# A change to a kernel

A Trainium2 kernel in raw Bass. Each change is traced through the code before it is run; then its result is given, and at the end why.

## The inputs

From the reference program:

~~~python
kernel_name = 'mk_vit_tower_d1_tok_img256_r4_2e78d6'
~~~

The reference program's inputs, by name, type and shape:

~~~text
x: float32 [4, 64, 64, 64]
L0_tok_qkv_w: float32 [192, 64]
L0_tok_qkv_b: float32 [192]
L0_tok_proj_w: float32 [64, 64]
L0_tok_proj_b: float32 [64]
L0_attn_norm_w: float32 [64]
L0_attn_in_proj_w: float32 [256, 64]
L0_attn_conv_w: float32 [128, 1, 4]
L0_attn_conv_b: float32 [128]
L0_attn_A_log: float32 [128, 16]
L0_attn_projB_w: float32 [16, 128]
L0_attn_projC_w: float32 [16, 128]
L0_attn_projDelta_w: float32 [128, 128]
L0_attn_projDelta_b: float32 [128]
L0_attn_D: float32 [128]
L0_attn_out_proj_w: float32 [64, 128]
L0_ffn_router_w1: float32 [64, 32]
L0_ffn_router_b1: float32 [32]
L0_ffn_router_w2: float32 [32, 6]
L0_ffn_router_b2: float32 [6]
L0_ffn_expert_w1: float32 [6, 64, 64]
L0_ffn_expert_b1: float32 [6, 64]
L0_ffn_expert_w2: float32 [6, 64, 64]
L0_ffn_expert_b2: float32 [6, 64]
L0_ffn_expert_w3: float32 [6, 64, 64]
L0_ffn_expert_b3: float32 [6, 64]
~~~

## The kernel

This version passes the check below. Parts that the changes do not touch are left out, as marked.

~~~python
from contextlib import ExitStack
import numpy as np
import concourse.bass as bass
from concourse import mybir
F32 = mybir.dt.float32
F32R = mybir.dt.float32r
ALU = mybir.AluOpType
ACT = mybir.ActivationFunctionType
X_AXIS = mybir.AxisListType.X
B, IMG, C = 4, 64, 64
HEADS, HD, WIN = 8, 8, 8
L = IMG * IMG
CH = 1024
NCH = B * L // CH
PER_IMAGE = L // CH
BAND = 512
NW = IMG // WIN
# ... lines 18 to 20 left out
E, EP, RH = 6, 3, 32
LN_EPS = 1e-5
RMS_EPS = 1.1920929e-07
SCALE = HD ** -0.5
KEPT = [("ident", 128), ("wq", 128), ("wq2", 128), ("wk", 128), ("wk2", 128), ("wv", 128), ("bias_qk", 4),
        ("cos", 64), ("sin", 64), ("wp", 128), ("conv_b", 1), ("delta_b", 1),
# ... lines 27 to 36 stand in the diff
    for name, n in plan:
        out[name] = (at, at + n)
        at += n
    return out, at
# ... lines 41 to 46 stand in the diff
A_USES += [(f"T{_w}", 1) for _w in range(NW)] + [("oT", 0), ("proj", 1)]
# ... lines 48 to 57 stand in the diff
class Signal:
    def __init__(self, sem, per):
        self.sem, self.per = sem, per
    def at(self, chunk, k):
        value = chunk * self.per + k
        return max(value, 0) if isinstance(value, int) else value
class Use:
    def __init__(self, bank, filled, drained, index):
        self.bank, self.index = bank, index
        self.fills, self.drains = filled, drained
        self.filled, self.drained = filled.sem, drained.sem
    def opens(self, chunk):
        return self.drains.at(chunk, self.index)
    def full(self, chunk):
        return self.fills.at(chunk, self.index + 1)
    def empty(self, chunk):
        return self.drains.at(chunk, self.index + 1)
def tower(nc, x, packed, select, out):
    with ExitStack() as ctx:
        def sb(name, shape, dt=F32):
            return ctx.enter_context(nc.sbuf_tensor(name, shape, dt))
        def sem(name):
            return ctx.enter_context(nc.semaphore(name))
        def sig(name, per):
            return Signal(sem(name), per)
        psum = [ctx.enter_context(nc.psum_tensor(f"bank{i}", [128, 512], F32)) for i in range(8)]
        decay_ps, b_ps, y_ps = psum[0:2], psum[2], psum[3]
        def bank_uses(stage, uses, first):
            count = [sum(b == bank for _, b in uses) for bank in range(max(b for _, b in uses) + 1)]
            signals = [(Signal(sem(f"{stage}_filled{b}"), n), Signal(sem(f"{stage}_drained{b}"), n))
                       for b, n in enumerate(count)]
            return {name: Use(psum[first + b], *signals[b], [n for n, x in uses if x == b].index(name))
                    for name, b in uses}
# ... lines 91 to 101 stand in the diff
        a_neg = sb("a_neg", [128, NU])
        h_bias = sb("h_bias", [128, C])
        rw2_2 = sb("rw2_2", [2 * RH, 2 * E])
        rb1_2 = sb("rb1_2", [2 * RH, 1])
        xin = sb("xin", [128, 8, C])
        xT = sb("xT", [128, NW * 64])
        rot = sb("rot", [128, 4, 512])
        q_diag = sb("q_diag", [128, NW, 128])
# ... lines 110 to 115 stand in the diff
        att = sb("att", [128, NW, C])
        attT = xT
        hid = sb("hid", [128, NW, C])
        cen = sb("cen", [128, NW, C])
        sq = sb("sq", [128, NW, C])
# ... lines 121 to 131 left out
        hc = sb("hc", [128, 8, BAND])
        state = sb("state", [128, NU])
        y_gated = sb("y_gated", [128, NW, 2, 64])
        h1 = sb("h1", [128, NW, C])
        fcen = sb("fcen", [128, NW, C])
        fsq = sb("fsq", [128, NW, C])
        fn = fsq
        st_f = sb("st_f", [128, 20, NW])
        rt = sb("rt", [128, 14, NW, E])
# ... lines 141 to 154 stand in the diff
            lo2, hi2 = lo + a, hi if b is None else lo + b
            if lo >= N_KEPT:
                return once[:, lo2 - N_KEPT:hi2 - N_KEPT]
            return wts[:, lo2:hi2]
        def rows(name, n, a=0, b=None):
            return col(name, a, b)[0:n]
        loaded, staged, placed = sem("loaded"), sem("staged"), sem("placed")
# ... lines 162 to 167 stand in the diff
        ln1_dve = sig("ln1_dve", 16)
        ln1_act = sig("ln1_act", 5)
        ln1_pool = sig("ln1_pool", 4)
        tail_kept = sig("tail_kept", 1)
# ... lines 172 to 189 left out
        route_dve = sig("route_dve", 25)
# ... lines 191 to 193 left out
        def past(k):
            return not isinstance(k, int) or k >= 0
# ... lines 196 to 198 left out
        def has(k):
            return not isinstance(k, int) or 0 <= k < NCH
# ... lines 201 to 215 left out
        def _(sp):
# ... lines 217 to 234 left out
            def heads(k, first, last):
                if first == 0:
                    sp.wait_ge(roped.sem, roped.at(k, 1))
                for i in range(first, last):
                    half, h = i // HEADS, i % HEADS
# ... lines 240 to 242 left out
            def queries(k):
                sp.wait_ge(roped.sem, roped.at(k, 2))
# ... lines 245 to 248 left out
            def keep(k, which):
                dram, src, done = ((delta_dram, delta, 3), (xdel_dram, xdel, 4))[which]
                sp.wait_ge(soft_pool.sem, soft_pool.at(k, done))
                sp.dma_start(dram[bass.ts(k, DI), :], src[:, :]).then_inc(kept.sem, 16)
            def store(k, first, last):
                if first == 0:
                    sp.wait_ge(F["out"].drained, F["out"].empty(k))
                for i in range(first, last):
                    par, r = i // WIN, i % WIN
                    dst = out[bass.ts(k * 2 + par, WIN), :, :].rearrange("i (w j) h -> i j w h", w=NW)
                    sp.dma_start(dst[r], res[8 * i:8 * i + 8, :, :]).then_inc(stored.sem, 16)
            def body(c, odd):
                for n in range(SLOTS):
                    far = ahead(c, n, 5)
                    if far:
                        spread_delta(*far)
# ... lines 265 to 272 stand in the diff
                        if 16 <= n < 21:
                            heads(c + 3, 3 * (n - 16), 16 if n == 20 else 3 * (n - 15))
                        if n == 21:
                            queries(c + 3)
                    if has(c + 1):
                        if n == 20:
                            keep(c + 1, 0)
                        if n == 22:
                            keep(c + 1, 1)
# ... lines 282 to 299 stand in the diff
        def _(pe):
            ident = col("ident")
            def turn(to, src, unit, waits):
# ... lines 303 to 305 left out
            def spread_b(k, q, h):
# ... lines 307 to 310 left out
                pe.matmul(b_ps[:, :], col("wb"), xz[:, q, h, :], start=True, stop=True).then_inc(b_full.sem, 1)
            def collect(k, q, quad):
# ... lines 313 to 317 left out
                for g in range(4):
                    n = 4 * quad + g
                    pe.wait_ge(weighted.sem, weighted.at(k, n + 1))
                    last = pe.matmul(y_ps[32 * g:32 * g + 32, :], col("y_sel", 32 * i, 32 * i + 32), hc[:, n % 8, :],
                                     start=False, stop=True, skip_group_check=True)
                last.then_inc(y_quads.sem, 1)
            def fill(use, k):
                if use.index or past(k - 1):
                    pe.wait_ge(use.drained, use.opens(k))
            def attend(k, s):
                if s == 0:
# ... lines 329 to 331 left out
                    for i in range(8):
                        half, at = i // 4, 128 * (i % 4)
# ... lines 334 to 342 left out
                for v in range(2):
                    if s == 5 + v:
                        use = A[f"v{v}"]
                        fill(use, k)
                        for i in range(4):
                            w = 4 * v + i
                            for half in range(2):
                                last = pe.matmul(use.bank[64 * half:64 * half + 64, 128 * i:128 * i + 128],
# ... lines 351 to 358 left out
                if s == 30:
# ... lines 360 to 362 left out
                    for i in range(4):
                        last = pe.transpose(use.bank[:, 128 * i:128 * i + 128], att[:, 2 * i:2 * i + 2, :], ident)
                    last.then_inc(use.filled, 1)
                if s == 31:
                    use = A["proj"]
                    fill(use, k)
                    pe.wait_ge(A["oT"].drained, A["oT"].empty(k))
                    for i in range(4):
                        last = pe.matmul(use.bank[:, 128 * i:128 * i + 128], attT[:, 128 * i:128 * i + 128], col("wp"),
                                         start=True, stop=True)
                    last.then_inc(use.filled, 1)
# ... lines 374 to 378 left out
                pe.matmul(use.bank[:, :], q_diag[:, w, :], k_heads[:, w, :, :], start=True, stop=True)\
                  .then_inc(use.filled, 1)
# ... lines 381 to 395 stand in the diff
                    pe.wait_ge(A["v1"].drained, A["v1"].empty(k))
                    pe.wait_ge(A["v0"].drained, A["v0"].empty(k))
                pe.wait_ge(A[f"T{w}"].drained, A[f"T{w}"].empty(k))
                use = A[f"P{w}"]
                fill(use, k)
                for hp in range(4):
                    for par in range(2):
                        last = pe.matmul(use.bank[64 * par:64 * par + 64, 18 * hp:18 * hp + 18],
                                         probsT[:, w % 2, 128 * hp + 64 * par:128 * hp + 64 * par + 64],
                                         v_diag[:, w, 4 * par + hp, :], start=True, stop=True)
                last.then_inc(use.filled, 1)
            def prepare(k, q, n):
                for s, i2 in ((4, 0), (5, 1)):
                    if n == s:
# ... lines 410 to 412 left out
                        for i in range(4):
                            last = turn(use.bank[0:64, 128 * i:128 * i + 128], xn[:, 4 * i2 + i, :], ident, i == 0)
                        last.then_inc(use.filled, 1)
                for h in range(2):
# ... lines 417 to 424 left out
                    if n == 8 + h:
                        use = Bk[f"z{h}"]
                        fill(use, k)
                        pe.matmul(use.bank[:, :], z_w[:, :], xnT[:, 2 + at:2 + at + BAND], start=True, stop=True)\
                          .then_inc(use.filled, 1)
# ... lines 430 to 436 stand in the diff
                fill(use, k)
                pe.matmul(use.bank[:, :], col(wt), xz[:, q, h, :], start=True, stop=True).then_inc(use.filled, 1)
            def second(k, q, n):
                if n == 2:
                    if past(k - 2):
# ... lines 442 to 448 stand in the diff
                    for w in range(NW):
                        last = pe.matmul(use.bank[:, C * w:C * w + C], y_gated[:, w, :, :], col("w_out"),
                                         start=True, stop=True)
                    last.then_inc(use.filled, 1)
                if n == 12:
                    use = F["fT"]
                    fill(use, k)
                    pe.wait_ge(ln2_pool.sem, ln2_pool.at(k, 2))
                    for i in range(4):
                        last = pe.transpose(use.bank[:, 128 * i:128 * i + 128], fn[:, 2 * i:2 * i + 2, :], ident)
                    last.then_inc(use.filled, 1)
                if n == 13:
# ... lines 461 to 467 stand in the diff
                    for i in range(4):
# ... lines 469 to 571 stand in the diff
        def _(act):
            def tables(name):
                act.preload_act_table_set(name)
            def copy(out_, in_):
                return act.activation(out_, in_, ACT.Copy)
# ... lines 577 to 583 left out
            def values_out(k, s):
                if s in AT["P"]:
                    w = AT["P"].index(s)
                    use = A[f"P{w}"]
                    act.wait_ge(use.filled, use.full(k))
                    if w == 0 and past(k - 1):
                        act.wait_ge(att_ready.sem, att_ready.at(k - 1, 1))
                    copy(pv[:, w, :, :], use.bank[:, 0:72].rearrange("p (h c) -> p h c", h=HEADS)).then_inc(use.drained, 1)
            def attend(k, s):
                if s == 0:
                    use = A["xT"]
                    act.wait_ge(use.filled, use.full(k))
                    copy(xT[:, :].rearrange("p (w i j) -> p w i j", w=NW, i=WIN),
                         use.bank[:, :].rearrange("p (i w j) -> p w i j", w=NW, i=WIN)).then_inc(use.drained, 1)
                for v in range(2):
                    if s == 5 + v:
                        use = A[f"v{v}"]
                        act.wait_ge(use.filled, use.full(k))
                        for half in range(2):
                            p = slice(64 * half, 64 * half + 64)
                            last = copy(v_diag[p, 4 * v:4 * v + 4, :, 9 * half:9 * half + 8],
# ... lines 605 to 628 left out
            def prepare(k, q, n):
                for s, i2 in ((4, 0), (5, 1)):
                    if n == s:
# ... lines 632 to 635 left out
                        for par in range(2):
                            for half in range(2):
                                at = 2 + half + BAND * par
                                dst = xnT[64 * half:64 * half + 64, at:at + BAND].rearrange(
                                    "p (i w j) -> p w i j", i=8, w=8)[:, 4 * i2:4 * i2 + 4, :, :]
                                src = use.bank[0:64, :].rearrange("p (w a i j) -> p w a i j", w=4, a=2, i=8)[:, :, par, :, :]
                                last = copy(dst, src)
                        last.then_inc(use.drained, 1)
                for h in range(2):
# ... lines 645 to 651 left out
                    if n == 8 + h:
                        use = Bk[f"z{h}"]
                        act.wait_ge(use.filled, use.full(k))
                        copy(xz[:, q, 2 + h, :], use.bank[:, :]).then_inc(use.drained, 1)
                if n == 10:
                    tables("silu_and_others")
                    act.wait_ge(Bk["z1"].drained, Bk["z1"].empty(k))
                    act.activation(xz[:, q, :, :], xz[:, q, :, :], ACT.Silu).then_inc(silu_ready.sem, 1)
                    tables("natural_log_exp_and_others")
                for h in range(2):
                    if n == 11 + h:
                        use = Bk[f"d{h}"]
                        at = slice(BAND * h, BAND * h + BAND)
                        act.wait_ge(use.filled, use.full(k))
# ... lines 666 to 668 left out
                        act.activation(delta[:, at], use.bank[:, :], ACT.Relu, bias=col("delta_b"))
                        act.activation(ex_d[:, at], use.bank[:, :], ACT.Abs, bias=col("delta_b")).then_inc(use.drained, 1)
                if n == 13:
                    act.wait_ge(Bk["d1"].drained, Bk["d1"].empty(k))
# ... lines 673 to 679 stand in the diff
                    rep(k, "c1", 1)
            def rep(k, name, h):
                use = Bk[name]
                act.wait_ge(use.filled, use.full(k))
                if past(k - 1):
                    act.wait_ge(weighted.sem, weighted.at(k - 1, NU * h + NU))
                copy(c_rep[:, BAND * h:BAND * h + BAND], use.bank[:, :]).then_inc(use.drained, 1)
            def experts(k, n):
                if n == 6:
                    act.wait_ge(ln2_pool.sem, ln2_pool.at(k, 1))
                    act.activation(fsq[:, :, :], fcen[:, :, :], ACT.Square).then_inc(ln2_act.sem, 1)
                if n == 9:
                    inv_root(k, st_f, ln2_dve, (4, 3), ln2_act, (2, 4))
                if n == 12:
                    use = F["fT"]
                    act.wait_ge(use.filled, use.full(k))
                    copy(fT[:, :], use.bank[:, :]).then_inc(use.drained, 1)
                if n == 13:
# ... lines 698 to 704 stand in the diff
                if n == 18:
                    act.wait_ge(route_dve.sem, route_dve.at(k, 14))
                    act.activation(st_f[:, 14, :], st_f[:, 13, :], ACT.Exp).then_inc(route_act.sem, 1)
                if 24 <= n < 24 + 2 * EP:
                    i = n - 24
                    use = W[f"wb_{PAIRED[i]}"]
                    act.wait_ge(use.filled, use.full(k))
# ... lines 712 to 734 stand in the diff
                    if has(k):
                        values_out(k, s)
                    far = ahead(c, n, 2)
                    if far:
# ... lines 739 to 765 stand in the diff
            def refine(k, st, done, at, v, r0, dst, tmp):
                dve.tensor_tensor(st[:, tmp, :], st[:, r0, :], st[:, r0, :], ALU.mult).then_inc(done.sem, 1)
# ... lines 768 to 773 left out
                dve.tensor_tensor(st[:, dst, :], st[:, tmp, :], st[:, r0, :], ALU.mult).then_inc(done.sem, 1)
# ... lines 775 to 860 left out
                    dve.tensor_scalar(xnT[:, 0:3], xnT[:, CH:CH + 3], col("keep")[:, bass.ds(k, 1)], None, ALU.mult)\
# ... lines 862 to 867 left out
            def experts(k, q, n):
                st, done = st_f, ln2_dve
                if n == 5:
                    use = F["mo"]
                    dve.wait_ge(use.filled, use.full(k))
                    dve.wait_ge(ln1_pool.sem, ln1_pool.at(k, 4))
                    dve.tensor_tensor(h1[:, :, :], use.bank[:, :].rearrange("p (w h) -> p w h", w=NW), h_ln[:, q, :, :], ALU.add)\
                       .then_inc(use.drained, 1)
                    dve.wait_ge(F["mo"].drained, F["mo"].empty(k))
                    dve.tensor_reduce(st[:, 0, :], h1[:, :, :], X_AXIS, ALU.add).then_inc(done.sem, 1)
                    dve.wait_ge(done.sem, done.at(k, 1))
                    dve.tensor_scalar(st[:, 1, :], st[:, 0, :], 1.0 / C, None, ALU.mult).then_inc(done.sem, 1)
                if n == 8:
                    dve.wait_ge(ln2_act.sem, ln2_act.at(k, 1))
                    dve.tensor_reduce(st[:, 2, :], fsq[:, :, :], X_AXIS, ALU.add).then_inc(done.sem, 1)
                    dve.wait_ge(done.sem, done.at(k, 3))
                    dve.tensor_scalar(st[:, 3, :], st[:, 2, :], 1.0 / C, LN_EPS, ALU.mult, ALU.add).then_inc(done.sem, 1)
                if n == 10:
                    dve.wait_ge(ln2_act.sem, ln2_act.at(k, 3))
# ... lines 887 to 893 stand in the diff
                        dve.wait_ge(stored.sem, stored.at(k - 1, 256))
                    dve.tensor_tensor(res[:, :, :], use.bank[:, :].rearrange("p (w h) -> p w h", w=NW), h1[:, :, :],
                                      ALU.add).then_inc(use.drained, 1)
            def route(k, n):
# ... lines 898 to 903 left out
                if n == 15:
                    use = F["lg"]
                    dve.wait_ge(use.filled, use.full(k))
                    dve.tensor_tensor(rt[:, 0, :, :], use.bank[:, 0:NW * E].rearrange("p (w e) -> p w e", w=NW), rb2, ALU.add)\
                       .then_inc(use.drained, 1)
                    dve.wait_ge(F["lg"].drained, F["lg"].empty(k))
# ... lines 910 to 949 left out
                if n == 19:
# ... lines 951 to 960 left out
                    dve.tensor_copy(w_parts[:, :, 0, :], rt[:, 13, :, :]).then_inc(done.sem, 1)
# ... lines 962 to 964 left out
            def body(c, odd):
                for n in range(SLOTS):
# ... lines 967 to 974 left out
                            feed(*near)
                    if has(c - 1) and n == 2:
# ... lines 977 to 984 stand in the diff
                        attend(k, s)
                    if has(c + 2):
                        normalize(c + 2, n)
# ... lines 988 to 1011 stand in the diff
            def center(k, src, mean, dst, done):
                pool.tensor_tensor(dst[:, :, :], src[:, :, :], mean.unsqueeze(2).to_broadcast([128, NW, C]),
                                   ALU.subtract).then_inc(done.sem, 1)
            def scale(k, src, r, dst, done):
                pool.tensor_tensor(dst[:, :, :], src[:, :, :], r.unsqueeze(2).to_broadcast([128, NW, C]),
                                   ALU.mult).then_inc(done.sem, 1)
            def weigh(k, n):
                h, g = n // NU, group(n)
                pool.wait_ge(scanned.sem, scanned.at(k, n + 1))
                if n % NU == 0:
                    pool.wait_ge(Bk[f"c{h}"].drained, Bk[f"c{h}"].empty(k))
# ... lines 1023 to 1028 left out
                else:
                    pool.tensor_tensor(state[:, g:g + 1], hs[:, n % 4, BAND - 1:BAND],
                                       col("keep")[:, bass.ds(k + 1, 1)], ALU.mult).then_inc(stated.sem, 1)
# ... lines 1032 to 1073 left out
            def experts(k, n):
                if n == 5:
                    pool.wait_ge(ln2_dve.sem, ln2_dve.at(k, 2))
                    center(k, h1, st_f[:, 1, :], fcen, ln2_pool)
                if n == 11:
                    pool.wait_ge(ln2_dve.sem, ln2_dve.at(k, 8))
                    pool.wait_ge(ln2_pool.sem, ln2_pool.at(k, 1))
                    scale(k, fcen, st_f[:, 6, :], fn, ln2_pool)
                if 25 <= n < 25 + 2 * EP:
                    i = n - 25
                    j = PAIRED[i]
                    pool.wait_ge(W[f"wb_{j}"].drained, W[f"wb_{j}"].empty(k))
                    pool.tensor_tensor(ew[:, j, :], ew[:, j, :], wb[:, i % 2, :], ALU.mult).then_inc(weighed.sem, 1)
            def body(c, odd):
                for n in range(SLOTS):
# ... lines 1089 to 1091 left out
                    if has(c - 1):
                        experts(c - 1, n)
                    if has(k):
                        attend(k, s)
                    if has(c + 2):
# ... lines 1097 to 1113 stand in the diff
    s = np.zeros((128, N_SELECT), np.float32)
    def put(name, a, row=0, at=0):
        lo = COL[name][0] + at
        w[row:row + a.shape[0], lo:lo + a.shape[1]] = a
# ... lines 1118 to 1121 left out
    parts = [qkv[0:C], qkv[0:C][swap], qkv[C:2 * C], qkv[C:2 * C][swap]]
    biases = [qb[0:C], qb[0:C][swap], qb[C:2 * C], qb[C:2 * C][swap]]
    for half in range(2):
        at = 64 * half
# ... lines 1126 to 1146 left out
    for half in range(2):
# ... lines 1148 to 1184 left out
        for part in range(2):
# ... lines 1186 to 1195 left out
    packed, select = pack(v)
# ... lines 1197 to 1203 left out
~~~

## The check

Each version is built for the chip and then run in the instruction-level simulator with its race detector on. The run must end, and the outputs must be finite and agree with the reference within bounds. A version can fail by a data race, a semaphore race, a deadlock, NaN or inf, wrong values, a read of memory that it has not written, or a refusal by the build. The simulator fills memory that was never written with NaN and refuses most reads of bytes that still belong to an earlier tile.

## Change 1, to the kernel above

~~~diff
--- before.py
+++ after.py
@@ -27,10 +27,11 @@
         ("wdelta", 128), ("wb", 128), ("wc", 128), ("y_sel", 128),
         ("w_out", 64), ("rw1", 2 * RH), ("rb2", E), ("rev", E),
         ("ew1", 2 * EP * 128), ("eb1", EP), ("ew2", EP * 128), ("eb2", EP), ("ew3", EP * C),
-        ("eb3", NW * C), ("keep", NCH + 1)]
+        ("keep", NCH + 1)]
 ONCE = [("bv_rep", 128), ("wp_row", 64), ("normw", 1), ("conv_in", 128), ("conv_tap", 256), ("z_in", 128),
         ("d_skip", 1), ("a_log", NU), ("rb1", 1), ("rw2", E), ("headmask", 8)]
-PACKED = KEPT + ONCE
+APART = [("eb3", NW * C)]
+PACKED = KEPT + ONCE + APART
 SELECT = [("unit_sel", 8 * 128), ("w_sel", EP * 128)]
 def columns(plan):
     at, out = 0, {}
@@ -41,6 +42,7 @@
 COL, N_PACKED = columns(PACKED)
 SEL, N_SELECT = columns(SELECT)
 N_KEPT = sum(n for _, n in KEPT)
+N_ONCE = sum(n for _, n in ONCE)
 A_USES = [("xT", 0), ("k", 1), ("k2", 0), ("q", 1), ("q2", 0), ("v0", 0), ("v1", 1), ("S0", 0), ("S1", 0)]
 for _w in range(NW):
     A_USES += [(f"P{_w}", 0)] + ([(f"S{_w + 2}", 0)] if _w + 2 < NW else [])
@@ -48,10 +50,13 @@
 B_USES = [(n, 0) for n in ("n0", "n1", "conv0", "conv1", "z0", "z1", "d0", "d1", "c0", "c1")]
 PAIRED = (0, 3, 1, 4, 2, 5)
 W_USES = [(f"wb_{_j}", 0) for _j in PAIRED]
-EXPERTS_AT = {(16, False): "h2_0", (16, True): "h1_3", (17, False): "h2_3", (18, False): "h1_1", (19, False): "h2_1",
-              (20, False): "h1_4", (21, False): "h2_4", (21, True): "wT_0", (22, False): "h1_2", (22, True): "wT_1",
-              (23, False): "h2_2", (24, False): "h1_5", (25, False): "h2_5"}
-F_USES = [(n, 0) for n in ("mo", "fT", "r", "h1_0", "lg", *EXPERTS_AT.values(), "outT", "out")]
+G_USES = [(f"{_n}_{_e}", 0) for _e in range(EP) for _n in ("h1", "h2")]
+F_USES = [(n, 0) for n in ("mo", "fT", "r", "h1_0", "lg", "h2_0", "h1_1", "h2_1", "h1_2", "h2_2", "wT", "outT", "out")]
+LAYERS_PE = {(13, True): "h1_0", (16, False): "h2_0", (17, False): "h1_1", (18, True): "h2_1", (19, True): "h1_2",
+             (20, True): "h2_2"}
+LAYERS_ACT = {(14, False): ("h1_0", 0), (14, True): ("h1_0", 1), (16, True): ("h2_0", 0), (17, False): ("h2_0", 1),
+              (17, True): ("h1_1", 0), (18, False): ("h1_1", 1), (19, False): ("h2_1", 0), (19, True): ("h2_1", 1),
+              (20, False): ("h1_2", 0), (20, True): ("h1_2", 1), (21, False): ("h2_2", 0), (21, True): ("h2_2", 1)}
 SLOTS = 2 * NU
 AT = {"S": [9 + 2 * _w for _w in range(NW)], "max": [11 + 2 * _w for _w in range(NW)],
       "T": [12 + 2 * _w for _w in range(NW)], "P": [13 + 2 * _w for _w in range(NW)]}
@@ -91,11 +96,13 @@
         A = bank_uses("a", A_USES, 4)
         Bk = bank_uses("b", B_USES, 6)
         W = bank_uses("w", W_USES, 6)
+        G = bank_uses("g", G_USES, 6)
         F = bank_uses("f", F_USES, 7)
         delta_dram = nc.dram_tensor("delta_rows", (NCH * DI, CH), F32).ap()
         xdel_dram = nc.dram_tensor("xdel_rows", (NCH * DI, CH), F32).ap()
         wts = sb("wts", [128, N_KEPT])
-        w_sel = sb("w_sel", [2 * E, EP, 128], F32R)
+        w_sel = sb("w_sel", [4 * E, 2 * EP, 128], F32R)
+        ident_r = sb("ident_r", [128, 128], F32R)
         conv_w = sb("conv_w", [128, 2, 128])
         z_w = sb("z_w", [128, 128])
         d_diag = sb("d_diag", [128, 128])
@@ -110,6 +117,7 @@
         k_heads = sb("k_heads", [128, NW, HEADS, 64])
         v_diag = sb("v_diag", [128, NW, 8, 18])
         neg_max = sb("neg_max", [128, 2, HEADS])
+        shift = sb("shift", [128, 2, HEADS, 64], F32R)
         probsT = sb("probsT", [128, 2, 512])
         pv = sb("pv", [128, NW, HEADS, HD + 1])
         rec = sb("rec", [128, NW, HEADS])
@@ -141,14 +149,16 @@
         w_parts = sb("w_parts", [128, NW, 2, E], F32R)
         fT = sb("fT", [128, 512])
         rh = sb("rh", [2 * RH, 512])
-        wT = sb("wT", [2 * E, 2, 512], F32R)
-        eb3_2 = sb("eb3_2", [2 * E, C])
+        wT = sb("wT", [4 * E, 512], F32R)
+        eb3_2 = sb("eb3_2", [4 * E, 2, C])
+        ew3_x = sb("ew3_x", [128, EP * C])
+        eb2_x = sb("eb2_x", [128, EP])
         outT = sb("outT", [128, 512])
         e1 = sb("e1", [128, 2, 512])
         wb = e1
         ew = sb("ew", [128, 2 * EP, 512])
         res = sb("res", [128, NW, C])
-        staging = hc[:, 0, :]
+        staging = hc[:, 0:2, :].rearrange("p a b -> p (a b)")
         once = hc[:, 3:5, :].rearrange("p a b -> p (a b)")
         def col(name, a=0, b=None):
             lo, hi = COL[name]
@@ -162,6 +172,7 @@
         setup_pe, setup_act, setup_dve, setup_pool = sem("setup_pe"), sem("setup_act"), sem("setup_dve"), sem("setup_pool")
         x_in = sig("x_in", 16)
         roped = sig("roped", 2)
+        shift_ready = sig("shift_ready", NW)
         heads_in = sig("heads_in", 18 * 16)
         rec_ready = sig("rec_ready", 1)
         att_ready = sig("att_ready", 1)
@@ -265,8 +276,8 @@
                     far = ahead(c, n, 6)
                     if far:
                         spread_xdel(*far)
-                    if has(c - 2) and 2 <= n < 6:
-                        store(c - 2, 4 * (n - 2), 4 * (n - 1))
+                    if has(c - 2) and 4 <= n < 8:
+                        store(c - 2, 4 * (n - 4), 4 * (n - 3))
                     if has(c + 3):
                         if n == 8:
                             load(c + 3)
@@ -282,18 +293,32 @@
             lo, hi = COL["rw2"]
             bias = COL["rb1"][0]
             sp.dma_start(wts[:, :], packed[:, 0:N_KEPT]).then_inc(loaded, 16)
-            sp.dma_start(once[:, 0:N_PACKED - N_KEPT], packed[:, N_KEPT:N_PACKED]).then_inc(loaded, 16)
+            sp.dma_start(once[:, 0:N_ONCE], packed[:, N_KEPT:N_KEPT + N_ONCE]).then_inc(loaded, 16)
             at = SEL["w_sel"][0]
-            sp.dma_start(staging[0:2 * E, 0:EP * 128], select[0:2 * E, at:at + EP * 128]).then_inc(staged, 16)
+            src = select[0:2 * E, at:at + EP * 128]
+            sp.wait_ge(setup_pool, 1)
+            sp.dma_start(staging[0:2 * E, 0:EP * 128], src).then_inc(staged, 16)
+            dst = staging[2 * E:4 * E, EP * 128:2 * EP * 128].rearrange("p (e h c) -> p e h c", e=EP, h=2)
+            src = src.rearrange("p (e h c) -> p e h c", e=EP, h=2)
+            for half in range(2):
+                sp.dma_start(dst[:, :, half, :], src[:, :, 1 - half, :]).then_inc(staged, 16)
             for half in range(2):
                 p = slice(RH * half, RH * half + RH)
                 sp.dma_start(rb1_2[p, :], packed[0:RH, bias:bias + 1], allow_slow_non_contiguous=True).then_inc(placed, 16)
-            sp.wait_ge(setup_dve, 1)
+            sp.wait_ge(setup_dve, 2)
             for half in range(2):
                 p = slice(RH * half, RH * half + RH)
                 sp.dma_start(rw2_2[p, E * half:E * half + E], packed[0:RH, lo:hi]).then_inc(placed, 16)
                 b3 = COL["eb3"][0]
-                sp.dma_start(eb3_2[E * half:E * half + E, :], packed[0:E, b3:b3 + C]).then_inc(placed, 16)
+                for part in range(2):
+                    at = E * (2 * half + part)
+                    sp.dma_start(eb3_2[at:at + E, half, :], packed[0:E, b3:b3 + C]).then_inc(placed, 16)
+                p, other = slice(64 * half, 64 * half + 64), slice(64 - 64 * half, 128 - 64 * half)
+                lo, hi = COL["ew3"]
+                sp.dma_start(ew3_x[p, :], packed[other, lo:hi]).then_inc(placed, 16)
+                lo, hi = COL["eb2"]
+                sp.dma_start(eb2_x[p, :], packed[other, lo:hi], allow_slow_non_contiguous=True).then_inc(placed, 16)
+                lo, hi = COL["rw2"]
             run(sp, body)
             sp.wait_ge(stored.sem, stored.at(NCH - 1, 256))
         @block.tensor
@@ -381,15 +406,12 @@
             def turned(k, w):
                 use = A[f"T{w}"]
                 fill(use, k)
-                pe.wait_ge(A[f"S{w}"].drained, A[f"S{w}"].empty(k))
+                pe.wait_ge(shift_ready.sem, shift_ready.at(k, w + 1))
                 for hp in range(4):
                     at = slice(128 * hp, 128 * hp + 128)
                     pe.matmul(use.bank[:, at], k_heads[:, w, 2 * hp:2 * hp + 2, :], q_diag[:, w, :], start=True, stop=True)
-                    for half in range(2):
-                        h = 2 * hp + half
-                        last = pe.matmul(use.bank[64 * half:64 * half + 64, at],
-                                         neg_max[:, w % 2, h:h + 1].to_broadcast([128, 64]), ident,
-                                         start=False, stop=True, skip_group_check=True)
+                    last = pe.matmul(use.bank[:, at], shift[:, w % 2, 2 * hp:2 * hp + 2, :], ident_r[:, :],
+                                     start=False, stop=True, skip_group_check=True)
                 last.then_inc(use.filled, 1)
             def values(k, w):
                 if w == 0:
@@ -430,7 +452,9 @@
                     if n == 11 + h:
                         pe.wait_ge(silu_ready.sem, silu_ready.at(k, 1))
                         from_x(k, q, f"d{h}", "wdelta", h)
-                if n == 19:
+                if n == 22:
+                    if past(k - 2):
+                        pe.wait_ge(G["h2_2"].drained, G["h2_2"].empty(k - 2))
                     from_x(k, q, "c0", "wc", 0)
             def from_x(k, q, name, wt, h):
                 use = Bk[name]
@@ -442,7 +466,7 @@
                         pe.wait_ge(W["wb_5"].drained, W["wb_5"].empty(k - 2))
                     from_x(k, q, "c1", "wc", 1)
             def experts(k, n):
-                if n == 3:
+                if n == 4:
                     use = F["mo"]
                     fill(use, k)
                     pe.wait_ge(gated.sem, gated.at(k, 2))
@@ -461,7 +485,6 @@
                     use = F["r"]
                     fill(use, k)
                     pe.matmul(use.bank[0:2 * RH, :], col("rw1"), fT[:, :], start=True, stop=True).then_inc(use.filled, 1)
-                    layer1(k, 0)
                 if n == 14:
                     use = F["lg"]
                     fill(use, k)
@@ -469,103 +492,109 @@
                         last = pe.matmul(use.bank[:, 2 * E * i:2 * E * i + 2 * E], rh[:, 128 * i:128 * i + 128],
                                          rw2_2[:, :], start=True, stop=True)
                     last.then_inc(use.filled, 1)
-                if n == 26:
+                if n == 22:
+                    use = F["wT"]
+                    fill(use, k)
+                    pe.wait_ge(route_dve.sem, route_dve.at(k, 25))
+                    for i in range(4):
+                        last = pe.transpose(use.bank[0:4 * E, 128 * i:128 * i + 128],
+                                            w_parts[:, 2 * i:2 * i + 2, :, :].bitcast(F32), ident)
+                    last.then_inc(use.filled, 1)
+                if n == 25:
                     use = F["outT"]
                     fill(use, k)
                     for s in range(2):
-                        pe.matmul(use.bank[64 * s:64 * s + 64, :], eb3_2[:, :], wT[:, s, :].bitcast(F32),
+                        pe.matmul(use.bank[64 * s:64 * s + 64, :], eb3_2[:, s, :], wT[:, :].bitcast(F32),
                                   start=True, stop=True)
-                for e, slot in enumerate((26, 28, 30)):
+                for e, slot in enumerate((27, 29, 31)):
                     if n == slot:
                         layer3(k, e)
-                if n == SLOTS:
+                if n == SLOTS + 1:
                     use = F["out"]
                     fill(use, k)
                     for i in range(4):
                         last = pe.transpose(use.bank[:, 128 * i:128 * i + 128], outT[:, 128 * i:128 * i + 128], ident)
                     last.then_inc(use.filled, 1)
-            def layer(k, name):
-                what, j = name.split("_")
-                j = int(j)
-                if what == "h1":
-                    layer1(k, j)
-                if what == "h2":
-                    layer2(k, j)
-                if what == "wT":
-                    parts(k, j)
-            def parts(k, s):
-                use = F[f"wT_{s}"]
-                fill(use, k)
-                if s == 0:
-                    pe.wait_ge(route_dve.sem, route_dve.at(k, 25))
-                for i in range(4):
-                    last = pe.transpose(use.bank[0:2 * E, 128 * i:128 * i + 128],
-                                        w_parts[:, 2 * i + s, :, :].bitcast(F32), ident)
-                last.then_inc(use.filled, 1)
-            def weights(k, n, last_b):
+            def weights(k, n, before, chunk):
                 if 23 <= n < 23 + 2 * EP:
                     j = PAIRED[n - 23]
                     use = W[f"wb_{j}"]
                     fill(use, k)
-                    if n == 23 and last_b:
-                        name, chunk = last_b
-                        pe.wait_ge(Bk[name].drained, Bk[name].empty(chunk))
-                    pe.matmul(use.bank[:, :], w_sel[:, j % EP, :], wT[:, j // EP, :], start=True, stop=True)\
+                    if n == 23:
+                        pe.wait_ge(before.drained, before.empty(chunk))
+                    pe.matmul(use.bank[:, :], w_sel[:, j, :], wT[:, :], start=True, stop=True)\
                       .then_inc(use.filled, 1)
-            def layer1(k, j):
-                use = F[f"h1_{j}"]
-                fill(use, k)
-                at = 128 * j
-                pe.matmul(use.bank[:, :], col("ew1", at, at + 128), fT[:, :], start=True, stop=True)\
-                  .then_inc(use.filled, 1)
-            def layer2(k, j):
-                use = F[f"h2_{j}"]
-                fill(use, k)
-                at = 128 * (j % EP)
-                pe.matmul(use.bank[:, :], col("ew2", at, at + 128), e1[:, PAIRED.index(j) % 2, :], start=True, stop=True)\
-                  .then_inc(use.filled, 1)
+            def layers(k, n, late, before):
+                name = LAYERS_PE.get((n, late))
+                if name:
+                    what, e = name.split("_")
+                    if what == "h1":
+                        layer1(k, int(e), before)
+                    else:
+                        layer2(k, int(e))
+            def layer1(k, e, before):
+                uses = F[f"h1_{e}"], G[f"h1_{e}"]
+                for use in uses:
+                    fill(use, k)
+                if e == 0 and before:
+                    pe.wait_ge(before[0].drained, before[0].empty(before[1]))
+                for s, use in enumerate(uses):
+                    p, at = slice(64 * s, 64 * s + 64), 128 * (EP * s + e)
+                    pe.matmul(use.bank[:, :], col("ew1", at, at + 128)[p], fT[p, :], start=True, stop=True)\
+                      .then_inc(use.filled, 1)
+            def layer2(k, e):
+                uses = F[f"h2_{e}"], G[f"h2_{e}"]
+                for use in uses:
+                    fill(use, k)
+                for s, use in enumerate(uses):
+                    for par in range(2):
+                        p, to, at = slice(64 * par, 64 * par + 64), 64 * (par ^ s), 128 * e + 64 * par
+                        last = pe.matmul(use.bank[to:to + 64, :], col("ew2", at, at + 64)[p], e1[p, s, :],
+                                         start=True, stop=True)
+                    last.then_inc(use.filled, 1)
             def layer3(k, e):
                 use = F["outT"]
                 pe.wait_ge(weighed.sem, weighed.at(k, 2 * e + 2))
                 for s in range(2):
-                    last = pe.matmul(use.bank[64 * s:64 * s + 64, :], col("ew3", C * e, C * e + C), ew[:, EP * s + e, :],
+                    w3 = ew3_x[:, C * e:C * e + C] if s else col("ew3", C * e, C * e + C)
+                    last = pe.matmul(use.bank[64 * s:64 * s + 64, :], w3, ew[:, EP * s + e, :],
                                      start=False, stop=True, skip_group_check=True)
                 if e == EP - 1:
                     last.then_inc(use.filled, 1)
             def body(c, odd):
-                last_b = ("c0", c + 1) if has(c + 1) else ("c1", c) if has(c) else None
+                before_layers = ((Bk["d1"], c + 1) if has(c + 1) else (Bk["c1"], c) if has(c) else
+                                 (W["wb_5"], c - 2) if has(c - 2) else None)
+                before_weights = (Bk["c0"], c + 1) if has(c + 1) else (G["h2_2"], c - 1)
                 for n in range(SLOTS):
                     k, s = attention_at(c, n)
                     if has(c) and n == 14:
                         spread_b(c, odd, 1)
                     if has(c + 1) and n == 30:
                         spread_b(c + 1, 1 - odd, 0)
-                    if has(c - 2) and n == 0:
-                        experts(c - 2, SLOTS)
+                    if has(c - 2):
+                        experts(c - 2, SLOTS + n)
                     if has(c - 1) and n == 1:
                         collect(c - 1, 1 - odd, 7)
                     if has(c) and n % 4 == 1 and n >= 5:
                         collect(c, odd, (n - 5) // 4)
                     if has(c):
                         second(c, odd, n)
-                    if has(c - 1) and (n, False) in EXPERTS_AT:
-                        layer(c - 1, EXPERTS_AT[n, False])
                     if has(c - 1):
+                        layers(c - 1, n, False, before_layers)
                         experts(c - 1, n)
                     if has(c + 1):
                         prepare(c + 1, 1 - odd, n)
                     if has(k):
                         attend(k, s)
-                    if has(c - 1) and (n, True) in EXPERTS_AT:
-                        layer(c - 1, EXPERTS_AT[n, True])
                     if has(c - 1):
-                        weights(c - 1, n, last_b)
+                        layers(c - 1, n, True, before_layers)
+                        weights(c - 1, n, *before_weights)
             pe.wait_ge(loaded, 32)
             pe.matmul(y_ps[:, 0:C], rows("bv_rep", 65), rows("wp_row", 65), start=True, stop=True)\
               .then_inc(setup_pe, 1)
-            pe.wait_ge(placed, 96)
-            pe.wait_ge(setup_dve, 9)
-            pe.wait_ge(setup_pool, 6)
+            pe.wait_ge(placed, 192)
+            pe.wait_ge(setup_dve, 11)
+            pe.wait_ge(setup_pool, 7)
             pe.wait_ge(setup_act, 2)
             run(pe, body)
         @block.scalar
@@ -673,7 +702,7 @@
                     act.activation(ex_d[:, :], ex_d[:, :], ACT.Exp, scale=-1.0).then_inc(soft_act.sem, 1)
                     act.wait_ge(soft_act.sem, soft_act.at(k, 1))
                     act.activation(ln_d[:, :], ex_d[:, :], ACT.Ln, bias=1.0).then_inc(soft_act.sem, 1)
-                if n == 20:
+                if n == 22:
                     rep(k, "c0", 0)
             def second(k, n):
                 if n == 2:
@@ -698,7 +727,6 @@
                     use = F["r"]
                     act.wait_ge(use.filled, use.full(k))
                     act.activation(rh[:, :], use.bank[0:2 * RH, :], ACT.Relu, bias=rb1_2[:, :]).then_inc(use.drained, 1)
-                    layer(k, "h1_0")
                 if n == 15:
                     act.wait_ge(route_dve.sem, route_dve.at(k, 3))
                     act.activation(rt[:, 2, :, :], rt[:, 1, :, :], ACT.Exp).then_inc(route_act.sem, 1)
@@ -712,23 +740,32 @@
                     if i > 1 or past(k - 1):
                         act.wait_ge(weighed.sem, weighed.at(k, i - 1))
                     copy(wb[:, i % 2, :], use.bank[:, :]).then_inc(use.drained, 1)
-                if n == 31:
+                if n == 22:
+                    use = F["wT"]
+                    act.wait_ge(use.filled, use.full(k))
+                    copy(wT[:, :], use.bank[0:4 * E, :]).then_inc(use.drained, 1)
+                if n == SLOTS:
                     use = F["outT"]
                     act.wait_ge(use.filled, use.full(k))
                     copy(outT[:, :], use.bank[:, :]).then_inc(use.drained, 1)
-            def layer(k, name):
-                what, j = name.split("_")
-                j = int(j)
-                use, e = F[name], j % EP
-                act.wait_ge(use.filled, use.full(k))
-                if what == "h1":
-                    act.activation(e1[:, PAIRED.index(j) % 2, :], use.bank[:, :], ACT.Relu, bias=col("eb1", e, e + 1))\
-                       .then_inc(use.drained, 1)
-                if what == "h2":
-                    act.activation(ew[:, j, :], use.bank[:, :], ACT.Relu, bias=col("eb2", e, e + 1))\
-                       .then_inc(use.drained, 1)
-                if what == "wT":
-                    copy(wT[:, j, :], use.bank[0:2 * E, :]).then_inc(use.drained, 1)
+            def layers(k, n, late):
+                if (n, late) in LAYERS_ACT:
+                    name, s = LAYERS_ACT[n, late]
+                    what, e = name.split("_")
+                    e = int(e)
+                    use = (F, G)[s][name]
+                    act.wait_ge(use.filled, use.full(k))
+                    if what == "h1":
+                        act.activation(e1[:, s, :], use.bank[:, :], ACT.Relu, bias=col("eb1", e, e + 1)).then_inc(use.drained, 1)
+                    else:
+                        bias = eb2_x[:, e:e + 1] if s else col("eb2", e, e + 1)
+                        act.activation(ew[:, EP * s + e, :], use.bank[:, :], ACT.Relu, bias=bias).then_inc(use.drained, 1)
+            def shift_out(k, s):
+                if s in AT["max"]:
+                    w = AT["max"].index(s)
+                    act.wait_ge(A[f"S{w}"].drained, A[f"S{w}"].empty(k))
+                    copy(shift[:, w % 2, :, :], neg_max[:, w % 2, :].unsqueeze(2).to_broadcast([128, HEADS, 64]))\
+                        .then_inc(shift_ready.sem, 1)
             def body(c, odd):
                 for n in range(SLOTS):
                     k, s = attention_at(c, n)
@@ -739,27 +776,30 @@
                         decay(*far)
                     if has(c):
                         second(c, n)
-                    if has(c - 1) and (n, False) in EXPERTS_AT:
-                        layer(c - 1, EXPERTS_AT[n, False])
+                    if has(k):
+                        shift_out(k, s)
                     if has(c - 1):
+                        layers(c - 1, n, False)
                         experts(c - 1, n)
+                    if has(c - 2):
+                        experts(c - 2, SLOTS + n)
                     if has(c + 1):
                         prepare(c + 1, 1 - odd, n)
                     if has(k):
                         attend(k, s)
                     if has(c + 2):
                         normalize(c + 2, n)
-                    if has(c - 1) and (n, True) in EXPERTS_AT:
-                        layer(c - 1, EXPERTS_AT[n, True])
+                    if has(c - 1):
+                        layers(c - 1, n, True)
             act.wait_ge(loaded, 32)
             act.activation(a_neg[:, :], col("a_log"), ACT.Exp).then_inc(setup_act, 1)
             act.wait_ge(setup_act, 1)
             act.activation(a_neg[:, :], a_neg[:, :], ACT.Copy, scale=-1.0).then_inc(setup_act, 1)
             act.wait_ge(setup_act, 2)
             tables("natural_log_exp_and_others")
-            act.wait_ge(placed, 96)
-            act.wait_ge(setup_pool, 6)
-            act.wait_ge(setup_dve, 9)
+            act.wait_ge(placed, 192)
+            act.wait_ge(setup_pool, 7)
+            act.wait_ge(setup_dve, 11)
             run(act, body)
         @block.vector
         def _(dve):
@@ -887,7 +927,7 @@
                     refine(k, st_f, ln2_dve, 4, 3, 5, 6, 7)
                 if 15 <= n < 20:
                     route(k, n)
-                if n == SLOTS + 1:
+                if n == SLOTS + 3:
                     use = F["out"]
                     dve.wait_ge(use.filled, use.full(k))
                     if past(k - 1):
@@ -977,8 +1017,8 @@
                         gated_out(c - 1, 1 - odd, 1)
                     if has(c) and n == 19:
                         gated_out(c, odd, 0)
-                    if has(c - 2) and n == 1:
-                        experts(c - 2, odd, SLOTS + 1)
+                    if has(c - 2):
+                        experts(c - 2, odd, SLOTS + n)
                     if has(c + 1):
                         prepare(c + 1, n)
                     if has(k):
@@ -988,24 +1028,26 @@
                     if has(c - 1):
                         experts(c - 1, 1 - odd, n)
             dve.memset(rw2_2[:, :], 0.0).then_inc(setup_dve, 1)
+            dve.memset(eb3_2[:, :, :], 0.0).then_inc(setup_dve, 1)
             dve.memset(xnT[:, :], 0.0).then_inc(setup_dve, 1)
             dve.wait_ge(loaded, 32)
-            dve.wait_ge(staged, 16)
-            dve.tensor_copy(w_sel[:, :, :], staging[0:2 * E, 0:EP * 128].rearrange("p (a b) -> p a b", a=EP))\
+            dve.wait_ge(staged, 48)
+            dve.tensor_copy(w_sel[:, :, :], staging[0:4 * E, 0:2 * EP * 128].rearrange("p (a b) -> p a b", a=2 * EP))\
                .then_inc(setup_dve, 1)
+            dve.tensor_copy(ident_r[:, :], col("ident")).then_inc(setup_dve, 1)
             dve.tensor_scalar(d_diag[:, :], col("ident"), col("d_skip"), None, ALU.mult).then_inc(setup_dve, 1)
             dve.tensor_scalar(conv_w[:, 0, :], col("conv_in"), col("normw"), None, ALU.mult).then_inc(setup_dve, 1)
             dve.tensor_scalar(z_w[:, :], col("z_in"), col("normw"), None, ALU.mult).then_inc(setup_dve, 1)
-            dve.wait_ge(setup_dve, 5)
+            dve.wait_ge(setup_dve, 7)
             dve.tensor_tensor(conv_w[:, 1, :], conv_w[:, 0, :], col("conv_tap", 128, 256), ALU.mult)\
                .then_inc(setup_dve, 1)
-            dve.wait_ge(setup_dve, 7)
+            dve.wait_ge(setup_dve, 9)
             dve.tensor_tensor(conv_w[:, 0, :], conv_w[:, 0, :], col("conv_tap", 0, 128), ALU.mult)\
                .then_inc(setup_dve, 1)
             dve.wait_ge(setup_pe, 1)
             dve.tensor_copy(h_bias[:, :], y_ps[:, 0:C]).then_inc(setup_dve, 1)
-            dve.wait_ge(setup_dve, 9)
-            dve.wait_ge(setup_pool, 6)
+            dve.wait_ge(setup_dve, 11)
+            dve.wait_ge(setup_pool, 7)
             run(dve, body)
         @block.gpsimd
         def _(pool):
@@ -1097,17 +1139,18 @@
                         normalize(c + 2, n)
                     if has(c + 1):
                         prepare(c + 1, 1 - odd, n)
+            pool.memset(staging[0:4 * E, :], 0.0).then_inc(setup_pool, 1)
             pool.memset(q_diag[:, :, :], 0.0).then_inc(setup_pool, 1)
             pool.memset(v_diag[:, :, :, :], 0.0).then_inc(setup_pool, 1)
             pool.memset(k_heads[:, :, :, :], 0.0).then_inc(setup_pool, 1)
             for half in range(2):
-                pool.wait_ge(setup_pool, 2 + half)
+                pool.wait_ge(setup_pool, 3 + half)
                 pool.memset(v_diag[64 * half:64 * half + 64, :, :, 9 * half + 8:9 * half + 9], 1.0)\
                     .then_inc(setup_pool, 1)
-            pool.wait_ge(setup_pool, 5)
+            pool.wait_ge(setup_pool, 6)
             pool.memset(state[:, :], 0.0).then_inc(setup_pool, 1)
-            pool.wait_ge(setup_pool, 6)
-            pool.wait_ge(setup_dve, 9)
+            pool.wait_ge(setup_pool, 7)
+            pool.wait_ge(setup_dve, 11)
             run(pool, body)
 def pack(v):
     w = np.zeros((128, N_PACKED), np.float32)
~~~

### Trace

1. The hunks, in order.
 - Plan tables: `eb3` leaves KEPT for APART; N_ONCE is new.
 - Schedules: G_USES is new on bank 6, F_USES is shorter on bank 7, and LAYERS_PE and LAYERS_ACT replace EXPERTS_AT.
 - Buffers: `w_sel` becomes [24, 6, 128], and `ident_r`, `shift`, `ew3_x` and `eb2_x` are new. `wT` becomes [24, 512], `eb3_2` [24, 2, 64], and `staging` hc slots 0 and 1.
 - Signal `shift_ready`, 8 per chunk.
 - SP: stores move to n 4..7, with new setup DMAs.
 - PE: `turned` uses `shift`; c0 moves to n=22; mo, wT, outT, layer3 and out move; the pairwise layers 1 and 2 are new; the waits in `weights` change.
 - ACT: c0 copy at 22, wT copy at 22, outT copy at SLOTS, `layers`, `shift_out`.
 - DVE, Pool and setup: renumbered counts, memsets of `eb3_2` and `staging`.

2. Setup counts.
 - DVE: rw2_2 1, eb3_2 2, xnT 3, w_sel 4, ident_r 5, d_diag 6, conv_w0 7, z_w 8, conv_w1 9, conv_w0 again 10, h_bias 11. The waits 7, 9 and 11 fit.
 - Pool: staging 1, q_diag 2, v_diag 3, k_heads 4, ones 5 and 6, state 7. `setup_pool, 3 + half` covers v_diag.
 - `placed`: 2 + 2 x 5 = 12 DMAs, which is 192.
 - `staged`: 3 DMAs, 48, sent after the Pool memset by `sp.wait_ge(setup_pool, 1)`.
 - `eb3_2` is zeroed before its DMAs through `setup_dve, 2`.
 - N_ONCE is 737 with NU = 16, inside the 1024 columns of `once`.
 These agree.

3. Does the layout with swapped halves stay consistent? For s=1, `layer2` writes `to = 64 * (par ^ s)`, so the two experts trade halves. `eb2_x` and `ew3_x` take `other`, and the second staging block takes `1 - half`. The wT rows are s*12 + part*6 + e; `staging[2 * E:4 * E, EP * 128:...]` holds j 3..5 and the rest is zero. `eb3_2` rows E*(2*half+part), column half, match. Consistent. The pack lines for the K=64 slice of `ew1` are left out.

4. Are the row tiles safe in PSUM? In layer1 the two row tiles write banks 7 and 6. In layer2 s=0 they write one bank, partitions 0-63 and 64-127, hence different quadrants. The Trainium skill's PSUM page reports the measured error for different row tiles in one bank and quadrant; the vendor guide it quotes is stricter, speaking of the same bank. Within each of these pairs nothing shares a quadrant of one bank.

5. Is `shift` rewritten while PE reads it? The copy for w+2 waits for `S{w+2}` drained. S{w+2} follows P{w} in bank 4, so its fill waits for P{w} drained. P{w} waits for `A[f"T{w}"].drained`, and T{w} follows the read of shift. The same chain covers `neg_max`. An fp32r rounding of the shift cancels in the softmax division. Operands: both `shift` and `ident_r` are F32R and written by ACT and DVE copies; whether a group may mix them with fp32 the Trainium skill does not say.

6. Bank 6 has three users: Bk, G and W.
 - Body c: d1 (c+1) at n=12. h1_0 at (13, True) waits for d1 drained.
 - h2_2 is drained by ACT at (21, True). c0 at n=22 waits for `G["h2_2"]` of k-2 = c-1.
 - `weights` at 23 waits for c0 drained. c1 at the next n=2 waits for wb_5.
 - Without c+1, h1_0 waits for c1 of c, or wb_5 of c-2; `weights` waits for G h2_2.
 The bank itself is handed over in every case.

7. Bank 7: mo 0, fT 1, r 2, h1_0 3, lg 4, h2_0 5, ..., h2_2 9, wT 10, outT 11, out 12. PE issues them in that order, at n = 4, 12, 13, 13, 14, 16, ..., 20, 22, 25, SLOTS+1. DVE drains out at SLOTS+3, before the next mo at n=4. Since each fill waits for the earlier drain, the mixed ACT and DVE increments come in sequence.

8. Could PE and ACT block each other? PE (17, False) needs G h2_0 drained, which ACT does at (17, False), after `values_out` and `shift_out` of that slot. If PE fills that slot's P in its `attend`, which comes later, there would be a cycle. `attention_at` and the PE dispatch of `values` are left out, so this stays open. PE (19, True) and (20, True) wait for ACT's late position of the same slot, which needs only PE work already issued.

9. Who orders the reads of `wT`? ACT writes it at n=22: `copy(wT[:, :], use.bank[0:4 * E, :]).then_inc(use.drained, 1)`. PE reads it from n=23: `pe.matmul(use.bank[:, :], w_sel[:, j, :], wT[:, :], ...)`. In `weights` the waits are `fill(use, k)` on W and `before`; F["wT"].drained is not among them. The first PE wait on that count is the fill of outT at n=25, two slots too late. In the passing version h2_2 at (23, False) came after wT_1 in F, so its fill carried the wait; that use is gone from there.

10. Does `before` cover it? Middle trip, has(c+1): `before` is c0 of c+1, drained by ACT at n=22 inside `prepare`. ACT's body calls `experts(c - 1, n)` before `prepare`, so the wT copy stands ahead of the c0 copy in ACT's FIFO, and the c0 count carries it.

11. Last trips. NCH = 4*4096/1024 = 16. At c = 16, has(c) and has(c+1) are false and has(c-1) is true, k = 15. `before_weights` is `(G["h2_2"], c - 1)`, drained by ACT at (21, True), ahead of the wT copy at n=22. W fill for wb_0 waits for `drains.at(15, 0)`, all of chunk 14, met long ago. Between the wT transposes at n=22 and the matmul at n=23, PE has no c0 (no prepare), no `second`, no collect and no spread_b; `attend` needs has(k), and with attention ahead of the scan there is no such k. The `layers` entries end at n=20. So PE may read `wT` while ACT is still waiting for PE's own transposes, and then ACT writes it. With c = 15 the same `before` applies for k = 14.

12. Could a weaker order save it? ACT needs `F["wT"].filled`, incremented by the last transpose; PE moves straight on to the matmul. Nothing makes PE wait for ACT, so the read races with the write and may take the weights of chunk 14.

13. Remaining: `e1` doubles as `wb`; wb_0 is copied after h2_2 was filled, so layer2's reads are done. `ew` is rewritten after the previous outT was filled, through the bank 7 chain. Stores wait for out drained. These hold.

14. Weighing. The unordered read of `wT` in the last bodies is present on every schedule and is what a race detector reports. The possible cycle at slot 17 rests on lines left out and ranks below it. Stale weights would give wrong values, but behind the race. The forecast is a data race on `wT` between ACT's copy and PE's `weights` matmul.

Verdict before the run: it fails with a data race (chance of passing: 7 in 100).

### Result

The version failed with a data race.

~~~text
RaceCondition: Single-core race (core 0)
WRITE(wT) without proper synchronization with prior op READ(wT) which is PE instruction #4443, but this WRITE is only synchronized with PE instructions through #4442.
Prior Instruction I-5918 :  PE Matmult wait:S[g_drained0]>=90 out=[dt.float32@bank6_set:[[512, 128], [1, 512]]] in=[dt.float32r@wT_set:[[512, 24], [1, 512]], dt.float32r@w_sel_set:[[768, 24], [1, 128]]] start_tensor_calc=True stop_tensor_calc=True tile_size=(32, 128) tile_position=(0, 0)  update:S[w_filled0]++1
Current Instruction I-8627 : ACT Activation wait:S[f_filled0]>=193 out=[dt.float32r@wT_set:[[512, 24], [1, 512]]] in=[dt.float32@bank7_set:[[512, 24], [1, 512]], 0, 1, 0] func=ActivationFunctionType.Copy  update:S[f_drained0]++1
~~~

## Trying a fix

Step 11 found this, in its c = 15 form: `g_drained0` >= 90 is 14*6 + 6, `G["h2_2"]` of chunk 14, on PE's read; `f_filled0` >= 193 is 14*13 + 11, `F["wT"]` of that chunk, on ACT's write. PE's first weights matmul lacks a wait for that drain.

~~~diff
--- before.py
+++ after.py
@@ -523,4 +523,5 @@
                     if n == 23:
                         pe.wait_ge(before.drained, before.empty(chunk))
+                        pe.wait_ge(F["wT"].drained, F["wT"].empty(k))
                     pe.matmul(use.bank[:, :], w_sel[:, j, :], wT[:, :], start=True, stop=True)\
                       .then_inc(use.filled, 1)
~~~

The new wait, for 13*k + 11 drains of F, puts the first `weights` matmul of every chunk behind ACT's copy of `wT`; the other five follow it in PE's queue. The bank 6 wait stays. No cycle is likely, since that copy needs only transposes PE issued at n = 22. The later F drains follow the counted one. What remains is a second fault hidden until now, in the last bodies or in the values of the swapped layout. Chance of passing: 86 in 100.

The patched version passed the check.

The run confirms that the added wait removes the race and that no other fault shows in the simulator; it was not run on a chip. It cures the fault, giving up only the freedom to start the `weights` matmul before the copy. Choosing `F["wT"]` in the last branch of `before_weights` is another place, untried. The forecast's "needs only transposes" omits ACT's earlier queue, partly left out, so its case against a cycle was partly a guess.

## Why change 1 failed

The deciding rule, from the Trainium skill's architecture page, is that engines run in parallel and meet only at semaphores. Before the change, the fill of `h2_2` at `(23, False)` followed `wT_1` on the same F counter, so it carried the wait for ACT's copies of `wT`. A chip could multiply by an older chunk's weights (not run).

The trace in hindsight. Steps 9 to 11 decided it and hold: the missing wait, the c0 drain that hides it, and the last bodies where that falls away. Step 11 works c = 16 and adds "With c = 15 the same `before` applies for k = 14"; the race was reported in that earlier body.

Step 11's remark on `attend` rests on the left-out `attention_at`; step 3's slice of `ew1` and step 8's cycle also rest on lines left out. The patched version keeps the order doubted in step 8 and the mix of fp32 and F32R doubted in step 5, and it passed: the build did not refuse the mix, and the simulated run ended without the cycle. Whether a chip sums such a mixed group correctly was not tested.

To carry over. When uses are reordered on a shared drain counter or moved off it, list which waits each old fill carried for other buffers, and recheck them in the last loop bodies, where a wait chosen by `has(c + 1)` switches to a different, earlier event.
